# A change to a kernel

A Trainium2 kernel in raw Bass. Each change is traced through the code before it is run; then its result is given, and at the end why.

## The inputs

From the reference program:

~~~python
kernel_name = 'mk_xattn_seq_d2_seqx_r4_954af4'
~~~

The reference program's inputs, by name, type and shape:

~~~text
x: float32 [16, 256, 512]
ctx_2048: float32 [16, 256, 512]
mask_1x1xSxS2_fc1: float32 [1, 1, 256, 256]
mask_Bx1xSxS2_ff1: float32 [16, 1, 256, 256]
L0_xattn_ln1_s: float32 [512]
L0_xattn_ln1_b: float32 [512]
L0_xattn_w_qkv: float32 [512, 1536]
L0_xattn_b_qkv: float32 [1536]
L0_xattn_w_ao: float32 [512, 512]
L0_xattn_b_ao: float32 [512]
L0_xattn_ln2_s: float32 [512]
L0_xattn_ln2_b: float32 [512]
L0_xattn_w_q: float32 [512, 512]
L0_xattn_b_q: float32 [512]
L0_xattn_w_kv: float32 [512, 1024]
L0_xattn_b_kv: float32 [1024]
L0_xattn_w_co: float32 [512, 512]
L0_xattn_b_co: float32 [512]
L0_xattn_ln3_s: float32 [512]
L0_xattn_ln3_b: float32 [512]
L0_xattn_w1: float32 [512, 2048]
L0_xattn_b1: float32 [2048]
L0_xattn_w2: float32 [2048, 512]
L0_xattn_b2: float32 [512]
L1_xattn_ln1_w: float32 [512]
L1_xattn_ln1_b: float32 [512]
L1_xattn_ln2_w: float32 [512]
L1_xattn_ln2_b: float32 [512]
L1_xattn_maa_x: float32 [512]
L1_xattn_maa_w: float32 [512]
L1_xattn_maa_k: float32 [512]
L1_xattn_maa_v: float32 [512]
L1_xattn_maa_r: float32 [512]
L1_xattn_maa_g: float32 [512]
L1_xattn_maa_w1: float32 [512, 160]
L1_xattn_maa_w2: float32 [5, 32, 512]
L1_xattn_time_decay: float32 [512]
L1_xattn_decay_w1: float32 [512, 64]
L1_xattn_decay_w2: float32 [64, 512]
L1_xattn_faaaa: float32 [32, 16, 1]
L1_xattn_Wr: float32 [512, 512]
L1_xattn_Wk: float32 [512, 512]
L1_xattn_Wv: float32 [512, 512]
L1_xattn_Wg: float32 [512, 512]
L1_xattn_Wo: float32 [512, 512]
L1_xattn_gn_w: float32 [512]
L1_xattn_gn_b: float32 [512]
L1_xattn_fmaa_k: float32 [512]
L1_xattn_fmaa_r: float32 [512]
L1_xattn_fWk: float32 [512, 512]
L1_xattn_fWr: float32 [512, 512]
L1_xattn_fWv: float32 [512, 512]
~~~

## The kernel

This version passes the check below. Parts that the changes do not touch are left out, as marked.

~~~python
from contextlib import ExitStack
import concourse.bass as bass
import numpy as np
from concourse import mybir
F32 = mybir.dt.float32
F32R = mybir.dt.float32r
ALU = mybir.AluOpType
ACT = mybir.ActivationFunctionType
AX = mybir.AxisListType.X
P = 128
B, T, C = 16, 256, 512
KC = C // P
TC = T // P
# ... lines 14 to 17 left out
RH, RS = 32, 16
# ... lines 19 to 33 left out
class Units:
# ... lines 35 to 39 left out
        for name, _, reader in uses:
# ... lines 41 to 44 left out
    def emptied(self, it, name):
        per = self.per[self.reader(name)]
        return it * per + (per + self.order[name])
    def emptied_last(self, it, name):
        return it * self.per[self.reader(name)] + self.order[name]
    def reader(self, name):
# ... lines 51 to 53 left out
    def before(self, it, name):
        here = self.at[name]
        same = [u for u in self.uses if u[1] == self.unit(name)]
        k = same.index(self.uses[here])
        last = same[k - 1]
        per = self.per[last[2]]
        return last[2], it * per + (self.order[last[0]] + (per if k else 0))
def col(cols, name, c):
    return cols[:, COL_AT[name] + c:COL_AT[name] + c + 1]
def layernorm_stats(nc, x, stats, mv, ve):
    for tc in range(TC):
        nc.vector.bn_stats(stats[:, tc, :], x[:, tc, :])
    nc.vector.drain()
    for tc in range(TC):
        nc.vector.bn_aggr(mv[:, tc, :], stats[:, tc, :])
    nc.vector.drain()
    return nc.vector.tensor_scalar(ve[:, :], mv[:, :, 1], EPS, None, ALU.add)
def layernorm_apply(nc, x, mv, rstd, xhat):
    for tc in range(TC):
        last = nc.vector.tensor_scalar(xhat[:, tc, :], x[:, tc, :], mv[:, tc, 0:1], rstd[:, tc:tc + 1],
                                       ALU.subtract, ALU.mult)
    return last
def attention_phase(nc, d, w, dsem, cross):
# ... lines 77 to 79 left out
    LT = 3
    FILLS = {0: ["k2", "ctx2"], 1: ["q3"], 2: ["k3"], 4: ["ctx3"], 5: ["v0"],
             6: ["v1"] + (["encT0", "encT1"] if cross else []), 7: ["lnT0", "lnT1", "out0"], 8: ["out1", "ctx0"], 9: ["q0"],
             10: ["k0"], 11: ["q1"], 12: ["k1", "ctx1"], 15: ["q2"]}
    PART = {"attn": ("k2", "q3", "k3", "v0", "v1", "ctx0", "ctx1"), "lag": ("ctx2", "ctx3", "out0", "out1"),
            "front": ("encT0", "encT1", "lnT0", "lnT1", "q0", "k0", "q1", "k1", "q2")}
    PART_OF = {name: part for part, names in PART.items() for name in names}
    SHIFT = {"attn": 0, "lag": -1, "front": 1}
    units = Units([(name, i % 4, "act" if name in ("lnT0", "lnT1") else "dve")
                   for i, name in enumerate(name for n in range(NH) for name in FILLS.get(n, []))])
    with ExitStack() as ctx:
        def sb(name, *shape, dtype=F32):
            return ctx.enter_context(nc.sbuf_tensor(tag + name, list(shape), dtype))
        def split(name, *shape):
            return sb(name + "_high", *shape, dtype=F32R), sb(name + "_low", *shape, dtype=F32R)
        def sem(name):
            return ctx.enter_context(nc.semaphore(tag + name))
        x_in = sb("x_in", P, TC, C)
# ... lines 98 to 109 left out
        weights = {n: split("w_" + n, P, KC, C) for n in ("q", "k", "v", "o")}
# ... lines 111 to 121 left out
        mv = sb("mv", P, TC, 2)
# ... lines 123 to 128 left out
        row_loaded, x_loaded, xb_loaded = sem("row_loaded"), sem("x_loaded"), sem("xb_loaded")
        enc_loaded, mask_loaded, out_stored = sem("enc_loaded"), sem("mask_loaded"), sem("out_stored")
        mask_released = sem("mask_released")
        filled = sem("filled")
        emptied = {"act": sem("emptied_act"), "dve": sem("emptied_dve")}
        stats_ready, rstd_ready, xhat_ready = sem("stats_ready"), sem("rstd_ready"), sem("xhat_ready")
# ... lines 135 to 162 left out
        def iterations(engine, body):
            body(-1, ("front",))
            body(0, ("attn", "front"))
            with engine.Fori(1, B - 1) as k:
                body(k, ("attn", "lag", "front"))
            body(B - 1, ("attn", "lag"))
            body(B, ("lag",))
        with nc.Block() as block:
# ... lines 171 to 238 left out
            def _(pool):
# ... lines 240 to 242 left out
                def body(k, parts):
                    for n in range(NH):
                        if n == 1 and "lag" in parts:
                            pool.wait_ge(xb_loaded, 16 * k)
                            nc.gpsimd.tensor_tensor(xb[:, :, :], xb[:, :, :],
                                                    row_out[:, :].unsqueeze(1).to_broadcast([P, TC, C]),
                                                    ALU.add).then_inc(xb_ready, 1)
                        kk, h = behind(k, n, 1)
                        if ("lag" if n < 1 else "attn") in parts:
                            pool.wait_ge(rsum_ready, head(kk, h))
                            nc.gpsimd.tensor_tensor(prob[:, h % 4, :, :], prob[:, h % 4, :, :],
                                                    rsums[:, h, :].unsqueeze(2).to_broadcast([P, TC, T]),
                                                    ALU.mult).then_inc(prob_ready, 1)
                        if n == 5 and "front" in parts:
                            pool.wait_ge(stats_ready, k + 2)
                            nc.gpsimd.tensor_tensor(rstd[:, :], ve[:, :], w["neghalf"][:, :],
                                                    ALU.pow).then_inc(rstd_ready, 1)
                iterations(pool, body)
            @block.scalar
            def _(act):
# ... lines 263 to 294 left out
                def body(k, parts):
                    for n in range(NH):
                        if "attn" in parts:
                            act.wait_ge(t_ready, head(k, n))
                            for tc in range(TC):
                                op = nc.scalar.activation(prob[:, n % 4, tc, :], t[:, n % 2, tc, :], ACT.Exp,
                                                          bias=tmin[:, n, tc:tc + 1], scale=-1.0,
                                                          accum_out=psums[:, n, tc:tc + 1])
                            op.then_inc(exp_done, 1)
                        kk, h = behind(k, n, LT)
                        if ("lag" if n < LT else "attn") in parts:
                            act.wait_ge(pt_filled, head(kk, h))
                            g = h // HPC
                            if not first(kk) or g >= 2:
                                act.wait_ge(pv_done, kk * (NH // HPC) + (g - 1))
                            nc.scalar.copy(probT[:, h % (2 * HPC), :, :], ps_t[:, h % 2, :, :]).then_inc(pt_copied, 1)
                        for name in FILLS.get(n, []):
                            if name not in SPLIT and units.reader(name) == "dve":
                                continue
                            if PART_OF[name] in parts:
                                move(k, name)
                            else:
                                nc.scalar.drain()
                                act.sem_inc(high_ready if name in SPLIT else emptied["act"], 1)
                iterations(act, body)
            @block.vector
            def _(dve):
# ... lines 322 to 377 left out
                def body(k, parts):
                    if cross and "attn" in parts:
                        take_mask(k)
                    for n in range(NH):
# ... lines 382 to 394 left out
                        kk, h = behind(k, n, 1)
# ... lines 396 to 410 left out
            def _(pe):
# ... lines 412 to 419 left out
                def fill(k, name):
# ... lines 421 to 423 left out
                    if what in ("encT", "lnT"):
# ... lines 425 to 428 left out
                        src = x_in if what == "lnT" else enc
# ... lines 430 to 450 left out
                    else:
                        kk = k + SHIFT[PART_OF[name]]
# ... lines 453 to 466 left out
                def body(k, parts):
                    for n in range(NH):
                        if "attn" in parts:
                            m, g = n // HPC, n % HPC
                            if m % 2 == 0:
                                pe.wait_ge(stacked[g], 16 * 3 * (k * 2 + (m // 2 + 1)))
                            if not first(k) or n >= 2:
                                pe.wait_ge(s_read, head(k, n - 2))
                            for tc in range(TC):
                                op = nc.tensor.matmul(ps_s[:, n % 2, tc, :], stack[:, 0, g, m, tc * P:(tc + 1) * P],
                                                      stack[:, 1, g, m, :], start=True, stop=True)
                            op.then_inc(s_filled, 1)
                        kk, h = behind(k, n, LT)
                        if ("lag" if n < LT else "attn") in parts:
                            pe.wait_ge(prob_ready, head(kk, h))
                            if not first(kk) or h >= 2:
                                pe.wait_ge(pt_copied, head(kk, h - 2))
                            for kc in range(TC):
                                for tc in range(TC):
                                    op = nc.tensor.transpose(ps_t[:, h % 2, kc, tc * P:(tc + 1) * P],
                                                             prob[:, h % 4, tc, kc * P:(kc + 1) * P], w["ident"][:, :])
                            op.then_inc(pt_filled, 1)
                        for name in FILLS.get(n, []):
                            reader, value = units.before(k + 1, name)
                            pe.wait_ge(emptied[reader], value)
                            if PART_OF[name] in parts:
                                fill(k, name)
                            else:
                                nc.tensor.drain()
                                pe.sem_inc(filled, 1)
                iterations(pe, body)
def phase_b(nc, d, w, dsem):
    with ExitStack() as ctx:
        def sb(name, *shape):
            return ctx.enter_context(nc.sbuf_tensor("b_" + name, list(shape), F32))
        def sem(name):
            return ctx.enter_context(nc.semaphore("b_" + name))
        units = Units([("lnT0", 0, "act"), ("lnT1", 1, "act")] +
                      [(f"up{i}", (i + 2) % 6, "act") for i in range(FC // 2)] +
                      [("down0", 6, "dve"), ("down1", 7, "dve")])
        NU = FC // 2
        x_in = sb("x_in", P, TC, C)
        xb = sb("xb", P, TC, C)
        x4 = sb("x4", P, TC, C)
        xhat = sb("xhat", P, TC, C)
# ... lines 512 to 516 left out
        mv = sb("mv", P, TC, 2)
# ... lines 518 to 521 left out
        row_loaded, x_loaded, x4_stored = sem("row_loaded"), sem("x_loaded"), sem("x4_stored")
        filled = sem("filled")
        emptied = {"act": sem("emptied_act"), "dve": sem("emptied_dve")}
        stats_ready, rstd_ready, xhat_ready = sem("stats_ready"), sem("rstd_ready"), sem("xhat_ready")
# ... lines 526 to 529 left out
        with nc.Block() as block:
# ... lines 531 to 549 left out
            def _(pool):
                pool.wait_ge(row_loaded, 16)
                def inverse_deviation(k):
                    pool.wait_ge(stats_ready, k)
                    nc.gpsimd.tensor_tensor(rstd[:, :], ve[:, :], w["neghalf"][:, :], ALU.pow).then_inc(rstd_ready, 1)
# ... lines 555 to 634 left out
            def _(pe):
                def unit(it, name):
                    reader, value = units.before(it, name)
                    pe.wait_ge(emptied[reader], value)
                    return ps[:, units.unit(name), :]
                with pe.Fori(0, B) as it:
                    pe.wait_ge(xhat_ready, it + 1)
# ... lines 642 to 665 left out
                            op = nc.tensor.matmul(u, act2[:, m, tc * P:(tc + 1) * P], w["w2"][:, m, :],
                                                  start=(m == 0), stop=(m == FC - 1))
                        op.then_inc(filled, 1)
# ... lines 669 to 678 stand in the diff
    units = Units([(name, i % 2, reader) for i, (name, reader) in enumerate(order)])
    STEP_OF = {name: n for n in FILLS for name, _ in FILLS[n]}
    with ExitStack() as ctx:
        def sb(name, *shape, dtype=F32):
            return ctx.enter_context(nc.sbuf_tensor("c_" + name, list(shape), dtype))
        def sem(name):
            return ctx.enter_context(nc.semaphore("c_" + name))
        state1 = sb("state1", P, KC)
        xaT = sb("xaT", P, KC, T + 1)
        sx = sb("sx", P, KC, T)
        xmix = sb("xmix", P, 2, KC, T)
        x_in = xmix[:, 0, :, :].rearrange("p (t a) n -> p t (a n)", t=TC)
# ... lines 691 to 694 left out
        vh, vl = sb("vh", P, 2, KC, T, dtype=F32R), sb("vl", P, 2, KC, T, dtype=F32R)
        bonusT = sb("bonusT", P, 2, KC, T)
        g2T = sb("g2T", P, 2, KC, T)
        s0 = sb("s0", P, 2, KC, RS)
        S = sb("S", P, 2, KC, T)
        zh, zl = sb("zh", P, 2, KC, T, dtype=F32R), sb("zl", P, 2, KC, T, dtype=F32R)
        ba, bb, bc = sb("ba", P, KC, T), sb("bb", P, KC, T), sb("bc", P, KC, T)
# ... lines 702 to 709 stand in the diff
        norm = {n: (sb(n + "_stats", P, TC, 6), sb(n + "_mv", P, TC, 2), sb(n + "_ve", P, TC), sb(n + "_rstd", P, TC))
                for n in ("ln1", "ln2")}
        NG = TC * RH
        gmean, gvar, grstd, gtmp = sb("gmean", P, NG), sb("gvar", P, NG), sb("grstd", P, NG), sb("gtmp", P, NG)
        spread, gather = sb("spread", P, RS, P, dtype=F32R), sb("gather", P, P + RS - 1, dtype=F32R)
        w = {**w, **{n: sb(n, P, KC, C) for n in LATE_C}}
        acc = ctx.enter_context(nc.psum_tensor("c_acc", [P, KC, T], F32))
        vb = ctx.enter_context(nc.psum_tensor("c_vb", [P, KC, T], F32))
        ps = ctx.enter_context(nc.psum_tensor("c_ps", [P, 2, KC * T], F32))
        spread_loaded, spread_ready = sem("spread_loaded"), sem("spread_ready")
        late_loaded, zeros_ready = sem("late_loaded"), sem("zeros_ready")
        x_loaded, x5_loaded, s0_loaded, out_stored = sem("x_loaded"), sem("x5_loaded"), sem("s0_loaded"), sem("out_stored")
        filled = sem("filled")
        emptied = {"act": sem("emptied_act"), "dve": sem("emptied_dve")}
        stats_ready = {n: sem(n + "_stats_ready") for n in norm}
        rstd_ready = {n: sem(n + "_rstd_ready") for n in norm}
        xhat_ready = {n: sem(n + "_xhat_ready") for n in norm}
        shift_ready, xj_ready, ruk_ready, vh_ready = sem("shift_ready"), sem("xj_ready"), sem("ruk_ready"), sem("vh_ready")
# ... lines 728 to 730 left out
        summed, acc_read = sem("summed"), sem("acc_read")
        yc_ready, sq_ready, gvar_ready, gdev_ready, zn_ready = (
            sem("yc_ready"), sem("sq_ready"), sem("gvar_ready"), sem("gdev_ready"), sem("zn_ready"))
# ... lines 734 to 736 left out
        def channels(name):
            return ps[:, units.unit(name), :].rearrange("p (c n) -> p c n", c=KC)
# ... lines 739 to 743 left out
            return [x[:, 2 * i:2 * i + 2, :].rearrange("p c n -> p (c n)") for i in range(2)]
        def step(k, n):
            return k * RS + (n + 1)
# ... lines 747 to 757 stand in the diff
            @block.sync
            def _(sp):
                sp.sem_inc(out_stored, 16)
                def load_front(s):
                    sp.dma_start(x_in[:, :, :], x_d[s]).then_inc(x_loaded, 16)
                    sp.dma_start(state1[:, :], d["state_cols"][s][:, 1, :]).then_inc(x_loaded, 16)
                def load_s0(s, par):
                    sp.dma_start(s0[:, par, :, :], d["s0"][s]).then_inc(s0_loaded, 16)
                load_front(0)
                load_s0(0, 0)
                sp.dma_start(xcT[:, 0, 0:P + RS - 1], d["gather"]).then_inc(spread_loaded, 16)
# ... lines 769 to 772 left out
                def body(k, parts, par):
                    if "back" in parts:
                        sp.wait_ge(out_stored, 16 * k)
                        sp.dma_start(x5[:, :, :], x_d[k - 1]).then_inc(x5_loaded, 16)
                        sp.dma_start(state0[:, :], d["state_cols"][k - 1][:, 0, :]).then_inc(x5_loaded, 16)
# ... lines 778 to 798 stand in the diff
                nc.gpsimd.memset(tT[:, :, :], 0.0)
                nc.gpsimd.memset(wT[:, :, :, 0:1], 0.0).then_inc(zeros_ready, 1)
                def inverse_deviation(name, count):
                    _, _, ve, rstd = norm[name]
# ... lines 803 to 812 stand in the diff
                                                    ALU.mult).then_inc(z_ready, 1)
                        if "front" in parts:
                            for i, name in enumerate(MIX):
                                if STEP_OF["m" + name] == n:
                                    pool.wait_ge(emptied["dve"], units.emptied(k + 1, "m" + name))
                                    xj = xmix[:, (i + 1) % 2, :, :]
                                    nc.gpsimd.tensor_tensor(xj, xj, xaT[:, :, 1:T + 1], ALU.add).then_inc(xj_ready, 1)
                        if n == STEP_OF["o"] and "back" in parts:
                            inverse_deviation("ln2", k)
                iterations(pool, body)
            @block.scalar
            def _(act):
                act.wait_ge(zeros_ready, 1)
                act.sem_inc(emptied["act"], units.per["act"])
# ... lines 827 to 829 left out
                nc.scalar.copy(gather[:, :], xcT[:, 0, 0:P + RS - 1]).then_inc(spread_ready, 1)
# ... lines 831 to 836 left out
                def move(k, name, par):
                    other = 1 - par
# ... lines 839 to 855 left out
                    elif name == "dec1":
                        act.wait_ge(filled, units.filled(k + 1, name))
                        nc.scalar.activation(decT[:, :], channels(name)[0:DD, 0, :], ACT.Tanh).then_inc(emptied["act"], 1)
                    elif name == "dec2":
                        if not (isinstance(k, int) and k < 1):
                            act.wait_ge(scanned, k * RS)
# ... lines 862 to 865 left out
                        nc.scalar.drain()
                        nc.scalar.activation(wT[:, other, :, 1:T], wT[:, other, :, 1:T], ACT.Exp,
                                             scale=-1.0).then_inc(emptied["act"], 1)
                    elif name == "k":
                        act.wait_ge(filled, units.filled(k + 1, name))
                        nc.scalar.copy(kT[:, other, :, :], channels(name)).then_inc(emptied["act"], 1)
                    elif name == "r":
                        if not (isinstance(k, int) and k < 1):
                            act.wait_ge(z_ready, k * RS)
                        act.wait_ge(filled, units.filled(k + 1, name))
                        nc.scalar.copy(rT[:, other, :, :], channels(name)).then_inc(emptied["act"], 1)
                    elif name == "bonus":
                        act.wait_ge(filled, units.filled(k + 1, name))
                        nc.scalar.copy(bonusT[:, other, :, :], channels(name)).then_inc(emptied["act"], 1)
# ... lines 880 to 888 stand in the diff
                            op = nc.scalar.activation(zT[:, c, :], channels(name)[:, c, :], ACT.Identity,
                                                      bias=col(w["cols"], "gn_b", c), scale=col(w["cols"], "gn_w", c))
                        op.then_inc(emptied["act"], 1)
                    elif name == "xcT":
                        act.wait_ge(x5_loaded, 32 * k)
                        act.wait_ge(filled, units.filled(k + 1, name))
                        shifted(name, xcT, state0, "rln2_w", "rln2_b").then_inc(emptied["act"], 1)
                    elif name == "kk":
                        act.wait_ge(filled, units.filled(k + 1, name))
                        nc.scalar.activation(kkT[:, :, :], channels(name), ACT.Relu).then_inc(emptied["act"], 1)
                        nc.scalar.drain()
                        nc.scalar.activation(kkT[:, :, :], kkT[:, :, :], ACT.Square).then_inc(kk_ready, 1)
# ... lines 901 to 903 left out
                def body(k, parts, par):
                    for n in range(STEPS):
                        if n < RS and "wkv" in parts:
                            if n == 0:
                                act.wait_ge(s0_loaded, 16 * k + 16)
                            if not first(k) or n >= 2:
                                act.wait_ge(zl_ready, step(k, n - 2))
                            nc.scalar.copy(S[:, n % 2, :, 0], s0[:, par, :, n]).then_inc(a0_ready, 1)
                        if 1 <= n <= RS and "wkv" in parts:
                            act.wait_ge(z_ready, step(k, n - 1))
# ... lines 914 to 919 stand in the diff
                        for name, reader in FILLS.get(n, []):
                            if PART_OF.get(name, "front") in parts:
                                move(k, name, par)
                            elif reader == "act":
                                nc.scalar.drain()
                                act.sem_inc(emptied["act"], 1)
                iterations(act, body)
            @block.vector
            def _(dve):
                dve.sem_inc(emptied["dve"], units.per["dve"])
                dve.sem_inc(g_used, 1)
# ... lines 931 to 934 left out
                def shift(src, dst, mixes):
                    nc.vector.tensor_tensor(dst[:, :, :], src[:, :, 0:T], src[:, :, 1:T + 1], ALU.subtract)
                    nc.vector.drain()
                    for x, mix, ready in mixes:
                        for c in range(KC):
                            op = nc.vector.scalar_tensor_tensor(x[:, c, :], dst[:, c, :], col(w["cols"], mix, c),
                                                                src[:, c, 1:T + 1], ALU.mult, ALU.add)
                        op.then_inc(ready, 1)
                def mix(k, name):
                    dve.wait_ge(filled, units.filled(k + 1, "m" + name))
                    for c in range(KC):
                        op = nc.vector.scalar_tensor_tensor(xmix[:, (MIX.index(name) + 1) % 2, c, :],
                                                            channels("m" + name)[:, c, :],
# ... lines 948 to 954 stand in the diff
                        shift(xaT, sx, [(xmix[:, 0, :, :], "maa_x", shift_ready)])
                    for name in MIX:
                        if n == STEP_OF["m" + name]:
                            mix(k, name)
                    if n == STEP_OF["r"]:
                        dve.wait_ge(emptied["act"], units.emptied(k + 1, "r"))
                        for c in range(KC):
                            op = nc.vector.scalar_tensor_tensor(bonusT[:, other, c, :], rT[:, other, c, :],
                                                                col(w["cols"], "faaaa", c), kT[:, other, c, :],
                                                                ALU.mult, ALU.mult)
                        op.then_inc(ruk_ready, 1)
                    if n == STEP_OF["v"]:
                        dve.wait_ge(vh_ready, k + 2)
                        dve.wait_ge(emptied["act"], units.emptied(k + 1, "bonus"))
                        nc.vector.tensor_tensor(vl[:, other, :, :], channels("v"), vh[:, other, :, :], ALU.subtract)
                        nc.vector.tensor_tensor(bonusT[:, other, :, :], channels("v"), bonusT[:, other, :, :],
                                                ALU.mult)
                        nc.vector.drain()
                        dve.sem_inc(emptied["dve"], 1)
                def back(k, n, other):
                    ln2 = norm["ln2"]
                    if n == 0:
                        dve.wait_ge(filled, units.filled(k + 1, "y"))
                        nc.vector.reduce_sum(gmean[:, :], groups(tokens("y")), axis=AX)
                        nc.vector.drain()
                        nc.vector.tensor_scalar(gmean[:, :], gmean[:, :], 1.0 / RS, None, ALU.mult)
                        nc.vector.drain()
                        nc.vector.tensor_tensor(groups(by_token(yc)), groups(tokens("y")), over_group(gmean),
                                                ALU.subtract)
                        nc.vector.drain()
                        dve.sem_inc(emptied["dve"], 1)
                        dve.sem_inc(yc_ready, 1)
                    if n == 1:
                        dve.wait_ge(sq_ready, k)
                        nc.vector.reduce_sum(gvar[:, :], groups(by_token(sq)), axis=AX)
                        nc.vector.drain()
                        nc.vector.tensor_scalar(gvar[:, :], gvar[:, :], 1.0 / RS, EPS, ALU.mult,
                                                ALU.add).then_inc(gvar_ready, 1)
                    if n == 3:
                        dve.wait_ge(gdev_ready, k)
                        nc.vector.reciprocal(grstd[:, :], grstd[:, :])
                        nc.vector.drain()
                        nc.vector.tensor_tensor(gtmp[:, :], grstd[:, :], grstd[:, :], ALU.mult)
                        nc.vector.drain()
                        nc.vector.tensor_tensor(gtmp[:, :], gtmp[:, :], gvar[:, :], ALU.mult)
                        nc.vector.drain()
                        nc.vector.tensor_scalar(gtmp[:, :], gtmp[:, :], -0.5, 1.5, ALU.mult, ALU.add)
                        nc.vector.drain()
                        nc.vector.tensor_tensor(grstd[:, :], grstd[:, :], gtmp[:, :], ALU.mult)
                        nc.vector.drain()
                        nc.vector.tensor_tensor(groups(by_token(yc)), groups(by_token(yc)), over_group(grstd),
                                                ALU.mult).then_inc(zn_ready, 1)
                    if n == STEP_OF["zT"]:
                        dve.wait_ge(emptied["act"], units.emptied(k + 1, "zT"))
                        nc.vector.tensor_tensor(zT[:, :, :], zT[:, :, :], g2T[:, other, :, :], ALU.mult).then_inc(g_used, 1)
                    if n == STEP_OF["o"]:
                        dve.wait_ge(x5_loaded, 32 * k)
                        dve.wait_ge(filled, units.filled(k + 1, "o"))
                        nc.vector.scalar_tensor_tensor(x5[:, :, :], tokens("o"), 0.5, x5[:, :, :], ALU.mult,
                                                       ALU.add).then_inc(emptied["dve"], 1)
                        nc.vector.drain()
                        layernorm_stats(nc, x5, *ln2[:3]).then_inc(stats_ready["ln2"], 1)
                    if n == STEP_OF["o"] + 1:
                        dve.wait_ge(rstd_ready["ln2"], k)
                        layernorm_apply(nc, x5, ln2[1], ln2[3], by_token(xhat)).then_inc(xhat_ready["ln2"], 1)
                    if n == STEP_OF["xcT"]:
                        dve.wait_ge(emptied["act"], units.emptied(k + 1, "xcT"))
                        shift(xcT, sxc, [(xk2, "fmaa_k", shift2_ready), (xr2, "fmaa_r", shift2_ready)])
                    if n == STEP_OF["kv"]:
                        dve.wait_ge(emptied["act"], units.emptied(k + 1, "rr"))
                        dve.wait_ge(filled, units.filled(k + 1, "kv"))
                        nc.vector.scalar_tensor_tensor(by_token(gated), by_token(rrt), 1.0, tokens("kv"), ALU.add,
                                                       ALU.mult).then_inc(emptied["dve"], 1)
# ... lines 1028 to 1049 stand in the diff
                                dve.wait_ge(zl_ready, step(k, n - 2))
                            nc.vector.tensor_tensor(S[:, n % 2, :, 1:T], kT[:, par, :, 0:T - 1], vb[:, :, 0:T - 1],
                                                    ALU.mult).then_inc(a_ready, 1)
                            nc.vector.drain()
                            dve.wait_ge(a0_ready, step(k, n))
                            nc.vector.tensor_tensor_scan(flat(S[:, n % 2, :, :]), flat(wT[:, par, :, :]),
                                                         flat(S[:, n % 2, :, :]), 0.0, ALU.mult,
                                                         ALU.add).then_inc(scanned, 1)
                        if 1 <= n <= RS and "wkv" in parts:
                            dve.wait_ge(zh_ready, step(k, n - 1))
# ... lines 1060 to 1066 stand in the diff
                        if "front" in parts:
                            front(k, n, other)
                        if "back" in parts:
                            back(k, n, other)
                        for name, reader in FILLS.get(n, []):
                            if reader == "dve" and PART_OF.get(name, "front") not in parts:
                                nc.vector.drain()
                                dve.sem_inc(emptied["dve"], 1)
                iterations(dve, body)
            @block.tensor
            def _(pe):
                pe.wait_ge(dsem["c"], 16 * len(WEIGHTS_C))
                pe.wait_ge(zeros_ready, 1)
                def to_channel_layout(name, src):
                    for c in range(KC):
                        for tc in range(TC):
# ... lines 1083 to 1108 stand in the diff
                    elif name == "t":
                        pe.wait_ge(shift_ready, k + 2)
                        for n0, n in ((0, P), (P, DM)):
                            for c in range(KC):
                                op = nc.tensor.matmul(u[0:n, n0 // P, :], w["maa_w1"][:, c, n0:n0 + n],
                                                      xmix[:, 0, c, :], start=(c == 0), stop=(c == KC - 1))
# ... lines 1115 to 1121 left out
                    elif name == "dec1":
                        pe.wait_ge(xj_ready, NMIX * k + (NMIX + 1))
                        for c in range(KC):
                            op = nc.tensor.matmul(u[0:DD, 0, :], w["decay_w1"][:, c, :], xmix[:, 1, c, :],
                                                  start=(c == 0), stop=(c == KC - 1))
                    elif name == "dec2":
                        pe.wait_ge(emptied["act"], units.emptied(k + 1, "dec1"))
                        for c in range(KC):
# ... lines 1130 to 1140 stand in the diff
                            op = nc.tensor.matmul(to, w["same_head"][:, :], src, start=True, stop=True)
                    elif name == "y":
                        pe.wait_ge(acc_read, k)
                        for tc in range(TC):
                            for c in range(KC):
                                op = nc.tensor.transpose(tokens(name)[:, tc, c * P:(c + 1) * P],
                                                         yT[:, c, tc * P:(tc + 1) * P], w["ident"][:, :])
                    elif name == "zT":
                        pe.wait_ge(zn_ready, k)
                        op = to_channel_layout(name, by_token(yc))
# ... lines 1151 to 1170 stand in the diff
                            if n == 0:
                                pe.wait_ge(spread_ready, 2)
                                pe.wait_ge(emptied["dve"], units.emptied_last(k + 1, "v"))
                            if not first(k) or n >= 1:
                                pe.wait_ge(a_ready, step(k, n - 1))
                            for to, high, low in zip(halves(vb), halves(vh[:, par, :, :]), halves(vl[:, par, :, :])):
                                nc.tensor.matmul(to, spread[:, n, :], high, start=True, stop=False)
                                op = nc.tensor.matmul(to, spread[:, n, :], low, start=False, stop=True)
                            op.then_inc(vb_filled, 1)
                        j = n - 2
                        if j >= 0 and "wkv" in parts:
                            pe.wait_ge(zl_ready, step(k, j))
                            if j == 0 and not first(k):
                                pe.wait_ge(acc_read, k)
                            pick = gather[:, RS - 1 - j:RS - 1 - j + P]
                            for to, high, low in zip(halves(acc), halves(zh[:, j % 2, :, :]), halves(zl[:, j % 2, :, :])):
                                nc.tensor.matmul(to, pick, high, start=(j == 0), stop=False)
# ... lines 1188 to 1200 stand in the diff
             "Wo": (KC, C), "fWk": (KC, C)}
LATE_C = ("fWr", "fWv")
def build_program(nc, d, out):
    with ExitStack() as ctx:
        def sb(name, *shape):
            return ctx.enter_context(nc.sbuf_tensor("w_" + name, list(shape), F32))
# ... lines 1207 to 1269 left out
~~~

## The check

Each version is built for the chip and then run in the instruction-level simulator with its race detector on. The run must end, and the outputs must be finite and agree with the reference within bounds. A version can fail by a data race, a semaphore race, a deadlock, NaN or inf, wrong values, a read of memory that it has not written, or a refusal by the build. The simulator fills memory that was never written with NaN and refuses most reads of bytes that still belong to an earlier tile. The race detector takes semaphore waits and drains, with what follows from them, as order. Queue order serves between TensorE's matmuls and transposes, except in the row-tile case below; on another engine it does not order a compute instruction's write after an earlier compute instruction's read, whatever the distance. It also counts as data races, when nothing orders them, two engines on one PSUM bank and 32-partition quadrant, reads included; two matmuls from different row tiles of one tiling mode into one bank and quadrant; and two Pool instructions in which different Q7 cores both read or both write the same 16 partitions, the cores being counted from each operand's start partition. A wait on an engine's compute instruction covers its earlier compute instructions. Most reads of SBUF or PSUM bytes last written under another tensor's name are refused, padding included.

## Change 1, to the kernel above

~~~diff
--- before.py
+++ after.py
@@ -669,10 +669,11 @@
 def phase_c(nc, d, out, w, dsem):
     STEPS = RS + 2
     MIX = ("w", "k", "r", "v", "g")
-    FILLS = {0: [("g", "dve"), ("y", "dve")], 1: [("xaT", "act")], 2: [("t", "act")], 3: [("mw", "dve"), ("mk", "dve")],
-             4: [("dec1", "act")], 5: [("dec2", "act"), ("zT", "act")], 6: [("k", "act")], 7: [("mr", "dve"), ("o", "dve")],
-             9: [("r", "act"), ("xcT", "act")], 10: [("mv", "dve"), ("kk", "act")], 11: [("bonus", "act")],
-             12: [("v", "dve")], 13: [("mg", "dve"), ("rr", "act")], 15: [("kv", "dve")]}
+    FILLS = {0: [("y", "dve"), ("xaT", "act")], 1: [("g", "dve")], 2: [("t", "act")], 3: [("mw", "dve"), ("mk", "dve")],
+             4: [("dec1", "act"), ("zT", "act")], 5: [("dec2", "act")], 6: [("o", "dve")], 8: [("k", "act"), ("mr", "dve")],
+             9: [("xcT", "act")], 10: [("r", "act"), ("mv", "dve")], 11: [("bonus", "act")], 12: [("kk", "act")],
+             14: [("v", "dve"), ("mg", "dve")], 16: [("rr", "act")], 17: [("kv", "dve")]}
+    BEGUN = {0: "g", 5: "o", 7: "k", 9: "r", 11: "kk", 13: "v", 15: "rr"}
     PART_OF = {"g": "wkv", "y": "back", "zT": "back", "o": "back", "xcT": "back", "kk": "back", "rr": "back",
                "kv": "back"}
     order = [f for n in range(STEPS) for f in FILLS.get(n, [])]
@@ -702,8 +703,8 @@
         x5 = sb("x5", P, TC, C)
         state0 = sb("state0", P, KC)
         xcT = sb("xcT", P, KC, T + 1)
-        yT, sxc, gated = ba, ba, ba
-        yc, xhat, xk2, kkT = bb, bb, bb, bb
+        yT, sxc = ba, ba
+        yc, xhat, xk2, kkT, gated = bb, bb, bb, bb, bb
         sq, zT, xr2, rrt = bc, bc, bc, bc
         def by_token(x):
             return x[:, :, :].rearrange("p (t a) n -> p t (a n)", t=TC)
@@ -747,11 +748,13 @@
         def first(k):
             return isinstance(k, int) and k == 0
         def iterations(engine, body):
-            body(-1, ("front",), 1)
-            body(0, ("wkv", "front"), 0)
-            with engine.Fori(1, B - 1, 2) as k:
-                body(k, ("wkv", "back", "front"), 1)
-                body(k + 1, ("wkv", "back", "front"), 0)
+            body(-1, ("front", "norm"), 1)
+            body(0, ("wkv", "front", "norm"), 0)
+            with engine.Fori(1, B - 3, 2) as k:
+                body(k, ("wkv", "back", "front", "norm"), 1)
+                body(k + 1, ("wkv", "back", "front", "norm"), 0)
+            body(B - 3, ("wkv", "back", "front", "norm"), 1)
+            body(B - 2, ("wkv", "back", "front"), 0)
             body(B - 1, ("wkv", "back"), 1)
             body(B, ("back",), 0)
         with nc.Block() as block:
@@ -778,21 +781,13 @@
                     if "front" in parts and not (isinstance(k, int) and k < 0):
                         sp.wait_ge(a0_ready, step(k, 0))
                         load_s0(k + 1, 1 - par)
-                    if not (isinstance(k, int) and k >= B - 2):
+                    if "norm" in parts:
                         sp.wait_ge(filled, units.filled(k + 1, "v"))
                         load_front(k + 2)
                     if "back" in parts:
                         sp.wait_ge(out_ready, k)
                         sp.dma_start(out_d[k - 1], x5[:, :, :]).then_inc(out_stored, 16)
-                body(-1, ("front",), 1)
-                body(0, ("wkv", "front"), 0)
-                with sp.Fori(1, B - 3, 2) as k:
-                    body(k, ("wkv", "back", "front"), 1)
-                    body(k + 1, ("wkv", "back", "front"), 0)
-                body(B - 3, ("wkv", "back", "front"), 1)
-                body(B - 2, ("wkv", "back", "front"), 0)
-                body(B - 1, ("wkv", "back"), 1)
-                body(B, ("back",), 0)
+                iterations(sp, body)
                 sp.wait_ge(out_stored, (B + 1) * 16)
             @block.gpsimd
             def _(pool):
@@ -803,10 +798,11 @@
                     pool.wait_ge(stats_ready[name], count)
                     nc.gpsimd.tensor_tensor(rstd[:, :], ve[:, :], w["neghalf"][:, 0:TC],
                                             ALU.pow).then_inc(rstd_ready[name], 1)
+                inverse_deviation("ln1", 1)
                 def body(k, parts, par):
                     for n in range(STEPS):
-                        if n == 0 and "front" in parts:
-                            inverse_deviation("ln1", k + 2)
+                        if n == RS and "norm" in parts:
+                            inverse_deviation("ln1", k + 3)
                         if n < RS and "wkv" in parts:
                             pool.wait_ge(scanned, step(k, n))
                             nc.gpsimd.tensor_tensor(S[:, n % 2, :, :], S[:, n % 2, :, :], rT[:, par, :, :],
@@ -880,9 +876,6 @@
                     elif name == "v":
                         act.wait_ge(filled, units.filled(k + 1, name))
                         nc.scalar.copy(vh[:, other, :, :], channels(name)).then_inc(vh_ready, 1)
-                    elif name == "y":
-                        act.wait_ge(yc_ready, k)
-                        nc.scalar.activation(sq[:, :, :], yc[:, :, :], ACT.Square).then_inc(sq_ready, 1)
                     elif name == "zT":
                         act.wait_ge(filled, units.filled(k + 1, name))
                         for c in range(KC):
@@ -914,6 +907,9 @@
                             if not first(k) or n >= 3:
                                 act.wait_ge(summed, step(k, n - 3))
                             nc.scalar.copy(zh[:, (n - 1) % 2, :, :], S[:, (n - 1) % 2, :, :]).then_inc(zh_ready, 1)
+                        if n == 1 and "back" in parts:
+                            act.wait_ge(yc_ready, k)
+                            nc.scalar.activation(sq[:, :, :], yc[:, :, :], ACT.Square).then_inc(sq_ready, 1)
                         if n == 2 and "back" in parts:
                             act.wait_ge(gvar_ready, k)
                             nc.scalar.activation(grstd[:, :], gvar[:, :], ACT.Sqrt).then_inc(gdev_ready, 1)
@@ -948,7 +944,7 @@
                                                             col(w["cols"], "maa_" + name, c), sx[:, c, :], ALU.add, ALU.mult)
                     op.then_inc(emptied["dve"], 1)
                 def front(k, n, other):
-                    if n == 1:
+                    if n == 0:
                         dve.wait_ge(emptied["act"], units.emptied(k + 1, "xaT"))
                         if not (isinstance(k, int) and k < 0):
                             dve.wait_ge(filled, units.filled(k, "v"))
@@ -1028,22 +1024,18 @@
                         nc.vector.drain()
                         nc.vector.scalar_tensor_tensor(x5[:, :, :], by_token(gated), 0.5, x5[:, :, :], ALU.mult,
                                                        ALU.add).then_inc(out_ready, 1)
+                def layernorm_begin(s):
+                    nc.vector.drain()
+                    dve.wait_ge(x_loaded, 32 * s + 32)
+                    layernorm_stats(nc, x_in, *norm["ln1"][:3]).then_inc(stats_ready["ln1"], 1)
+                def layernorm_end(s):
+                    dve.wait_ge(rstd_ready["ln1"], s + 1)
+                    layernorm_apply(nc, x_in, norm["ln1"][1], norm["ln1"][3], x_in).then_inc(xhat_ready["ln1"], 1)
+                layernorm_begin(0)
+                layernorm_end(0)
                 def body(k, parts, par):
                     other = 1 - par
-                    ln1 = norm["ln1"]
                     for n in range(STEPS):
-                        if n == 0 and "back" in parts:
-                            nc.vector.drain()
-                            dve.wait_ge(summed, k * RS)
-                            nc.vector.tensor_tensor(yT[:, :, :], acc[:, :, :], bonusT[:, other, :, :],
-                                                    ALU.add).then_inc(acc_read, 1)
-                        if n == 0 and "front" in parts:
-                            nc.vector.drain()
-                            dve.wait_ge(x_loaded, 32 * k + 64)
-                            layernorm_stats(nc, x_in, *ln1[:3]).then_inc(stats_ready["ln1"], 1)
-                        if n == 1 and "front" in parts:
-                            dve.wait_ge(rstd_ready["ln1"], k + 2)
-                            layernorm_apply(nc, x_in, ln1[1], ln1[3], x_in).then_inc(xhat_ready["ln1"], 1)
                         if n < RS and "wkv" in parts:
                             dve.wait_ge(vb_filled, step(k, n))
                             if not first(k) or n >= 2:
@@ -1060,7 +1052,16 @@
                             half = (n - 1) % 2
                             nc.vector.tensor_tensor(zl[:, half, :, :], S[:, half, :, :], zh[:, half, :, :],
                                                     ALU.subtract).then_inc(zl_ready, 1)
-                        if n == 0 and "wkv" in parts:
+                        if n == RS and "norm" in parts:
+                            layernorm_begin(k + 2)
+                        if n == RS + 1 and "norm" in parts:
+                            layernorm_end(k + 2)
+                        if n == RS + 1 and "wkv" in parts:
+                            nc.vector.drain()
+                            dve.wait_ge(summed, k * RS + RS)
+                            nc.vector.tensor_tensor(yT[:, :, :], acc[:, :, :], bonusT[:, par, :, :],
+                                                    ALU.add).then_inc(acc_read, 1)
+                        if n == STEP_OF["g"] and "wkv" in parts:
                             dve.wait_ge(th_ready, k + 1)
                             nc.vector.scalar_tensor_tensor(g2T[:, par, :, :], g2T[:, par, :, :], 1.0, channels("g"),
                                                            ALU.add, ALU.mult).then_inc(emptied["dve"], 1)
@@ -1083,26 +1084,28 @@
                             op = nc.tensor.transpose(channels(name)[:, c, tc * P:(tc + 1) * P],
                                                      src[:, tc, c * P:(c + 1) * P], w["ident"][:, :])
                     return op
-                def project(name, weights, src):
-                    for m in range(KC):
+                def part_of(count, half):
+                    return range(half * (count // 2), (half + 1) * (count // 2))
+                def project(name, weights, src, half):
+                    for m in part_of(KC, half):
                         for c in range(KC):
                             op = nc.tensor.matmul(channels(name)[:, m, :], weights[:, c, m * P:(m + 1) * P],
                                                   src[:, c, :], start=(c == 0), stop=(c == KC - 1))
                     return op
-                def project_to_tokens(name, src, weights):
-                    for tc in range(TC):
+                def project_to_tokens(name, src, weights, half):
+                    for tc in part_of(TC, half):
                         for c in range(KC):
                             op = nc.tensor.matmul(tokens(name)[:, tc, :], src[:, c, tc * P:(tc + 1) * P],
                                                   weights[:, c, :], start=(c == 0), stop=(c == KC - 1))
                     return op
-                def mixed(k, i, name):
+                def mixed(k, i, name, half):
                     pe.wait_ge(xj_ready, NMIX * k + (NMIX + i + 1))
-                    return project(name, w["W" + name], xmix[:, (i + 1) % 2, :, :])
-                def fill(k, name, other):
+                    return project(name, w["W" + name], xmix[:, (i + 1) % 2, :, :], half)
+                def fill(k, name, other, half):
                     u = channels(name)
                     if name == "g":
                         pe.wait_ge(xj_ready, NMIX * k + NMIX)
-                        op = project(name, w["Wg"], xmix[:, 1, :, :])
+                        op = project(name, w["Wg"], xmix[:, 1, :, :], half)
                     elif name == "xaT":
                         pe.wait_ge(xhat_ready["ln1"], k + 2)
                         op = to_channel_layout(name, x_in)
@@ -1130,11 +1133,11 @@
                             op = nc.tensor.matmul(u[:, c, :], w["decay_w2"][0:DD, c * P:(c + 1) * P], decT[:, :],
                                                   start=True, stop=True)
                     elif name == "k":
-                        op = mixed(k, 1, name)
+                        op = mixed(k, 1, name, half)
                     elif name == "r":
-                        op = mixed(k, 2, name)
+                        op = mixed(k, 2, name, half)
                     elif name == "v":
-                        op = mixed(k, 3, name)
+                        op = mixed(k, 3, name, half)
                     elif name == "bonus":
                         pe.wait_ge(ruk_ready, k + 2)
                         for to, src in zip(halves(u), halves(bonusT[:, other, :, :])):
@@ -1151,20 +1154,22 @@
                     elif name == "o":
                         pe.wait_ge(late_loaded, 16 * len(LATE_C))
                         pe.wait_ge(g_used, k + 1)
-                        op = project_to_tokens(name, zT, w["Wo"])
+                        op = project_to_tokens(name, zT, w["Wo"], half)
                     elif name == "xcT":
                         pe.wait_ge(xhat_ready["ln2"], k)
                         op = to_channel_layout(name, by_token(xhat))
                     elif name == "kk":
                         pe.wait_ge(shift2_ready, 2 * k - 1)
-                        op = project(name, w["fWk"], xk2)
+                        op = project(name, w["fWk"], xk2, half)
                     elif name == "rr":
                         pe.wait_ge(shift2_ready, 2 * k)
-                        op = project_to_tokens(name, xr2, w["fWr"])
+                        op = project_to_tokens(name, xr2, w["fWr"], half)
                     else:
                         pe.wait_ge(kk_ready, k)
-                        op = project_to_tokens(name, kkT, w["fWv"])
-                    op.then_inc(filled, 1)
+                        project_to_tokens(name, kkT, w["fWv"], 0)
+                        op = project_to_tokens(name, kkT, w["fWv"], 1)
+                    if half:
+                        op.then_inc(filled, 1)
                 def body(k, parts, par):
                     for n in range(STEPS):
                         if n < RS and "wkv" in parts:
@@ -1188,13 +1193,20 @@
                                 op = nc.tensor.matmul(to, pick, low, start=False, stop=(j == RS - 1))
                             op.then_inc(summed, 1)
                         for name, _ in FILLS.get(n, []):
+                            if name not in BEGUN.values():
+                                reader, value = units.before(k + 1, name)
+                                pe.wait_ge(emptied[reader], value)
+                            if PART_OF.get(name, "front") in parts:
+                                fill(k, name, 1 - par, 1)
+                            else:
+                                nc.tensor.drain()
+                                pe.sem_inc(filled, 1)
+                        if n in BEGUN:
+                            name = BEGUN[n]
                             reader, value = units.before(k + 1, name)
                             pe.wait_ge(emptied[reader], value)
                             if PART_OF.get(name, "front") in parts:
-                                fill(k, name, 1 - par)
-                            else:
-                                nc.tensor.drain()
-                                pe.sem_inc(filled, 1)
+                                fill(k, name, 1 - par, 0)
                 iterations(pe, body)
 WEIGHTS_C = {"Wk": (KC, C), "Wv": (KC, C), "Wr": (KC, C), "Wg": (KC, C), "maa_w1": (KC, NMIX * DM),
              "maa_w2": (2, C), "decay_w1": (KC, DD), "decay_w2": (C,), "same_head": (P,),
~~~

### Trace

1. Diff, in order.
- FILLS reordered; BEGUN added. The order is y0 xaT1 g2 t3 mw4 mk5 dec1 6 zT7 dec2 8 o9 k10 mr11 xcT12 r13 mv14 bonus15 kk16 v17 mg18 rr19 kv20, with unit = index % 2.
- gated moves from ba to bb.
- iterations gains the part "norm" and peels B-3 and B-2; sync now uses iterations.
- Pool: ln1 deviation done once up front, then at n == RS with count k+3.
- Scalar: the square into sq moves out of move() into step 1.
- Vector: the shift moves to n == 0, layernorm to steps 16 and 17, the acc read to step 17, g to step 1.
- Tensor: projections are split in halves, the first half begun at the end of an earlier step.

2. Trip counts. Fori(1, 13, 2) covers k = 1..12, followed by 13, 14, 15, 16 with par 1, 0, 1, 0. "norm" holds for k = -1..13, so layernorm_begin(k + 2) covers samples 1..15, with sample 0 up front. x_loaded is awaited at 32*s + 32, and load_front(s) raises it by 32 per sample. The Pool counts are 1, then k+3 = s+1, which equals the awaited rstd_ready s+1. These agree.

3. Does layernorm race on x_in, mv or rstd? layernorm_begin starts with a drain, the stats contain drains, and layernorm_end waits for Pool. Loading x_in over xmix half 0 waits for filled "v", the last Tensor read of that half. The shift into half 0 at n == 0 waits for emptied xaT, which follows the transposes of x_in. Ordered.

4. xaT is now filled before g, so g's wait `pe.wait_ge(xj_ready, NMIX * k + NMIX)` no longer precedes Scalar's overwrite of xaT. Is Pool's mg add, which reads xaT, still ordered? From k = 1 on, Scalar at n = 16 of the previous trip waited for z_ready of step 15, a later Pool instruction. For k = 0, Pool's ln1 deviation at n = 16 of trip -1 leads through rstd_ready, xhat_ready and the xaT fill. Both routes cover the add.

5. ba. yT is written at n = 17 after a drain, so the sxc accesses are finished; the old yT was read by fill y, which Vector awaited at n = 0. The acc read waits for summed k*RS+RS, which Tensor raises at n = 17 after zl of step 15. Tensor's next use of acc waits for acc_read. No cycle.

6. bb and bc. gated is written after filled kv, so the kkT reads are done. yc is written after drains that follow the last gated read. sq is written after yc_ready, which follows the previous rrt read. zT follows zn_ready, after the sq read. Clean.

7. Halves. BEGUN's values are g, o, k, r, kk, v, rr, exactly the names whose helpers take half; kv does both halves itself. Each is finished first in the next step's fills: g 0→1, o 5→6, k 7→8, r 9→10, kk 11→12, v 13→14, rr 15→16. A unit is 1024 fp32, two 2 KiB banks, so a half fills one bank. Complete start/stop groups follow each other there, so no open group loses its written bits. The begin waits on emptied even when the part is absent.

8. Cycles. zT at step 4 needs zn_ready (Vector 3), gdev_ready (Scalar 2), gvar_ready (Vector 1), sq_ready (Scalar 1) and yc_ready (Vector 0, after y at Tensor 0). o needs g_used from Vector 4; ln2 runs at 6 and 7 and feeds xcT at 9; kk at 12 feeds kv at 17. Each needs an earlier step or an earlier part of the same one. No deadlock appears in the printed lines. Scalar's lines 901 to 903 are left out.

9. emptied["dve"] is a count, so Vector must increment in FILLS order. Vector-read units per trip: y1, g2, mw3, mk4, o5, mr6, mv7, v8, mg9, kv10; per = 10. Does every step keep this? Step 3 loops MIX as w, k, which matches mw, mk. Step 14 has `("v", "dve"), ("mg", "dve")`, v first. In front(), however, `for name in MIX: if n == STEP_OF["m" + name]: mix(k, name)` stands before `if n == STEP_OF["v"]`. At n = 14 Vector therefore runs mix(k, "g") first, and its increment is the eighth of the trip. The v block's `dve.sem_inc(emptied["dve"], 1)` is the ninth. Before the change v was at 12 and mg at 13, so this did not arise.

10. Can mg run before v is emptied? Tensor at step 14 finishes v in unit 1, then fills mg in unit 0, whose predecessor is kk16, read by Scalar. It needs nothing from v, so mix(k, "g") goes ahead with no deadlock and makes the eighth increment.

11. Who waits for count 8? rr19 is in unit 1 and its predecessor there is v17. At the end of Tensor step 15, `reader, value = units.before(k + 1, name)` gives the dve value of v. For k = 1 that is 2*10 + 8 = 28, with an initial 10 and 10 for each of trips -1 and 0 putting the trip's base at 30 and the index in doubt.

12. Correction of that base: before() subtracts nothing. With k = 0 as a position, value = it*per + order + per. For rr, k is its place in `same` and is nonzero, so value = 2*10 + 8 + 10 = 38. The base 30 plus eight increments is 38, met by mg's mix and not by v's block.

13. Does another wait order v's reads before rr? Tensor's step 15 waits are a_ready of step 14, issued by Vector before front(14), and zl_ready of step 13, also before front(14). rr adds `pe.wait_ge(shift2_ready, 2 * k)`, raised at Vector step 9. None covers Vector's `channels("v")` reads into vl and bonusT, or Scalar's vh copy, which was covered only through the v block. rr's half 0 writes tokens tc = 0, the first bank of unit 1, and v's reads span both banks. The write is unordered against them, and a PSUM bank conflict as well. It recurs on each trip with "back" and "front".

14. Other users of the swapped counts. Pool's mg add waits for count 9, after both, which is safe. The vb wait emptied_last("v") could be met early, but Tensor's kv fill or skip at step 17 has already waited for mg's count 9, so vl is complete. Trips -1 and 0 have no rr fill, so the fault first shows at k = 1.

15. Forecast: buffer reuse and trip counts hold, and no deadlock shows. The swapped v/mg increments let rr's first half overwrite v's PSUM unit while Vector may still read it, from trip 1. All increments come from one engine in order, so this is a data race, not a semaphore race. It should be reported ahead of any wrong value.

Verdict before the run: it fails with a data race (chance of passing: 4 in 100).

### Result

The version failed with a data race.

~~~text
PsumBankConflict: PSUM bank conflict (core 0): PE WRITE(c_ps) and the earlier Activation READ(c_ps) both use PSUM bank 6, partitions 0-31, and nothing orders them: the earlier instruction is Activation instruction #2994 and engine PE is only synchronized with Activation instructions through #2993.
Prior Instruction I-7636 : ACT TensorCopy wait:S[c_filled]>=R[Activation_tmp_7633] out=[dt.float32r@c_vh_set:[[2048, 128], [1, 1024]]] in=[dt.float32@c_ps_set+1024:[[2048, 128], [1, 1024]]]  update:S[c_vh_ready]++1
Current Instruction I-10911 :  PE Matmult wait:S[c_shift2_ready]>=R[PE_tmp_10807] out=[dt.float32@c_ps_set+1024:[[2048, 128], [1, 512]]] in=[dt.float32@c_fWr_set:[[2048, 128], [1, 512]], dt.float32@c_bc_set:[[1024, 128], [1, 128]]] start_tensor_calc=True stop_tensor_calc=False tile_size=(128, 128) tile_position=(0, 0) 
~~~

## Trying a fix

Steps 9 and 13 found it: Activation instruction #2994, I-7636, is the `vh` copy of `v`; I-10911 is `rr`'s first half on bank 6. Vector must count `v` before `mg`; moving the `MIX` loop behind the `v` block keeps `FILLS` and `BEGUN`. Other printed steps keep order.

~~~diff
--- before.py
+++ after.py
@@ -950,7 +950,4 @@
                             dve.wait_ge(filled, units.filled(k, "v"))
                         shift(xaT, sx, [(xmix[:, 0, :, :], "maa_x", shift_ready)])
-                    for name in MIX:
-                        if n == STEP_OF["m" + name]:
-                            mix(k, name)
                     if n == STEP_OF["r"]:
                         dve.wait_ge(emptied["act"], units.emptied(k + 1, "r"))
@@ -968,4 +965,7 @@
                         nc.vector.drain()
                         dve.sem_inc(emptied["dve"], 1)
+                    for name in MIX:
+                        if n == STEP_OF["m" + name]:
+                            mix(k, name)
                 def back(k, n, other):
                     ln2 = norm["ln2"]
~~~

The eighth increment of a trip now follows `vh_ready` and Vector's own reads of `v`, so `rr` waits for both readers. At step 10 the `r` block now precedes `mix(k, "v")`; Tensor fills `r` before `mv` and Scalar needs neither mix, so no cycle appears. The same holds for `v` before `mg` at step 14. The remaining risk is a second fault, hidden until now, in left-out lines. Chance of passing: 85 in 100.

The patched version passed the check.

The pass confirms the patch as a whole: the eighth increment waits for `v`'s readers, a cure in the simulator. It was not run on a chip. All of change 1 stays. Given up is the chance to run `mix(k, "g")` before the `v` block; the move also puts step 10's `mix(k, "v")` behind the `r` block and its wait on Scalar, more order than the fault needed.

## Why change 1 failed

`emptied["dve"]` is one counter, so its values mean something only if Vector increments it in the order of `FILLS`. The table and `front()` must therefore agree wherever two units with Vector as reader share a step. Before change 1, v at 12 and mg at 13 kept that order.

A chip could be harmed (not run): the Trainium skill's PSUM page says same-bank, same-quadrant overlap raises PSUM_COLLISION and corrupts reads, and rr may overwrite v early.

The trace in hindsight. Step 9 decided it, and steps 11 to 13 carried it to rr's first half; step 13 named the missing cover for "Scalar's vh copy", the reported pair. One false figure: step 11, "2\*10 + 8 = 28"; `before` adds per for a nonzero place, giving 38, as step 12 corrected. Step 12's own wording is also false where it says "With k = 0 as a position, value = it\*per + order + per": `(per if k else 0)` adds nothing at place 0, and only a nonzero place, such as rr's, gets per. The other counts recompute: base 30, ten Vector units per trip, v and rr both in unit 1. The message settles that neither a_ready nor zl_ready covers the copy. It does not show the Vector pair. Step 8's view of deadlock left Scalar's omitted lines open; the patched version's pass closes that for the simulator.

To carry over. When a schedule change reorders units with the same reader or puts two of them into one step, check that the reader's code increments the shared counter in the order that the table assumes. Otherwise a wait for one unit can be met by the other's release, which is a race unless some other order covers the first unit's reads.
